# A change to a kernel

A Trainium2 kernel in raw Bass. Each change is traced through the code before it is run; then its result is given, and at the end why.

## The inputs

From the reference program:

~~~python
kernel_name = 'mk_decoder_preln_d1_seqx_r4_1e4f9d'
~~~

The reference program's inputs, by name, type and shape:

~~~text
x: float32 [2, 512, 1024]
ctx_4096: float32 [2, 1024, 1024]
L0_attn_q_codes: int32 [1024, 4096]
L0_attn_q_scales: float32 [8, 4096]
L0_attn_k_codes: int32 [1024, 1024]
L0_attn_k_scales: float32 [8, 1024]
L0_attn_v_codes: int32 [1024, 1024]
L0_attn_v_scales: float32 [8, 1024]
L0_attn_o_codes: int32 [4096, 1024]
L0_attn_o_scales: float32 [32, 1024]
L0_xattn_x1_scale: float32 [1]
L0_xattn_x1_zp: float32 [1]
L0_xattn_x2_scale: float32 [1]
L0_xattn_x2_zp: float32 [1]
L0_ffn_weight: float32 [1024, 1024]
~~~

## The kernel

This version passes the check below. Parts that the changes do not touch are left out, as marked.

~~~python
from contextlib import ExitStack
import numpy as np
import concourse.bass as bass
from concourse import mybir
ALU = mybir.AluOpType
ACT = mybir.ActivationFunctionType
AX_X = mybir.AxisListType.X
F32 = mybir.dt.float32
F16 = mybir.dt.float16
BF16 = mybir.dt.bfloat16
I32 = mybir.dt.int32
P = 128
B, S, D = 2, 512, 1024
NH, NKV, HD, GS = 32, 8, 128, 128
RF = NH // NKV
TT = B * S // P
TB = S // P
KB = D // P
CTX = 1024
NB = D // S
# ... lines 21 to 37 left out
CHUNK = 8 * PIECE
KV_STREAM = 4 * 8
SLOTS = B * RF
N_SLOTS = NKV * SLOTS
FIRST_PIECES = 2 * B
N_CUT = NH * B
STREAM_FIRST = KV_STREAM + FIRST_PIECES
NEXT_FROM = SLOTS // 2
Q_AHEAD = 2
K_TILES = B * NKV
V_TILES = 2 * TT
K_RING = 4
K_BY_ACT = 2
K_BY_DVE = KB - K_BY_ACT
K_ALONE = 2
V_ALONE = 4
V_STAGES = 8
V_HERE = V_TILES - 2
BESIDE = ([("V", i) for i in range(V_ALONE, V_HERE - 1)] + [("Q", b) for b in range(B)] + [("V", V_HERE - 1)])
PAIRS = K_TILES - K_ALONE
Q_PAIR = 11
def beside_from(n):
    return n * len(BESIDE) // PAIRS
def v_over(x):
    return [BESIDE[j][1] for j in range(beside_from((x - 1) * KB) // KB, beside_from(x * KB) // KB)
            if x and BESIDE[j][0] == "V"]
K_PLACE = [0, 4, 1, 5, 2, 6, 3, 7]
V_CUT_AT = {x: (8 + 2 * x, 9 + 2 * x) for x in range(4)}
Q_CUT_AT = {x: x - 8 for x in range(8, 8 + FIRST_PIECES)}
ABS_FROM = 3
ABS_AT = {x: (2 * (x - ABS_FROM), 2 * (x - ABS_FROM) + 1) for x in range(ABS_FROM, ABS_FROM + KB)}
TABLE_AT = 6
# ... lines 70 to 76 stand in the diff
H3_BY_PE = 2
I1_BY_PE = 3
WF_PAIRS = KB // 2
WF_UNITS = WF_PAIRS * KB
WF_W = 2 * P
WF_FROM = (NKV - WF_PAIRS + 1) * SLOTS
def wf_late(p):
    if p < KB:
        return p
    return p - WF_FROM + KB - 1 if p > WF_FROM else None
def wf_early(p):
    if p < KB:
        return p + 1 if p + 1 < KB else None
    return p - WF_FROM + KB if p >= WF_FROM else None
def wf_loads(p):
    if p == 0:
        return [1, 2]
    if p < KB:
        return [p + 2]
    u = p - WF_FROM + KB + 1
    return [u] if p > WF_FROM and u < WF_UNITS else []
TWO_FROM = N_UNITS - CB
LATE_UNITS = range(2, UNITS)
def slot_pieces(i, first, last):
    h, b = divmod(i, B)
    out = [("O", b, h)]
    if not (first if i < NEXT_FROM else last):
        out.append(("Q", (h + 2) % RF, b))
    return list(enumerate(out))
def q_index(g, i):
    if isinstance(g, int) and g == 0 and i < NEXT_FROM:
        return STREAM_FIRST + i
    return g * (2 * SLOTS) + (STREAM_FIRST + 2 * i + 1)
def o_index(g, i):
    if isinstance(g, int) and g == 0 and i < NEXT_FROM:
        return STREAM_FIRST + NEXT_FROM + i
    if isinstance(g, int) and g == NKV - 1 and i >= NEXT_FROM:
        return g * (2 * SLOTS) + STREAM_FIRST + NEXT_FROM + i
    return g * (2 * SLOTS) + (STREAM_FIRST + 2 * i)
# ... lines 116 to 123 left out
TURN_BLOCKS = 3 * TURN_STEP + TB
# ... lines 125 to 128 left out
def build(nc, x_in, ctx_in, codes, scales, q_scales, q_scalars, ffn_w, rope_cos, rope_sin, ident_in, mask_in, out):
    with ExitStack() as ctx:
# ... lines 131 to 156 left out
        stats = sb("stats", [P, LN_AT_ONCE, NB, 6], F32)
# ... lines 158 to 175 left out
        o_table = work16[:, ao_w + 2 * TURN_W:ao_w + 2 * TURN_W + 2 * N_SLOTS * UNITS].bitcast(F32).rearrange(
            "p (s c) -> p s c", c=UNITS)
# ... lines 178 to 230 left out
        def x1_rows(t, h=None):
            c0, c1 = (0, CB) if h is None else (h * UNITS, (h + 1) * UNITS)
# ... lines 233 to 238 left out
        def h_bank(t):
            return (side_ps, score_ps, proj_ps, side_ps)[t] if t < TB else side_ps
# ... lines 241 to 248 left out
        def col_ps(b, h):
            return [q_ps, score_ps[:, 0, :], score_ps[:, 1, :], q_ps][b * NB + h]
# ... lines 251 to 299 left out
        q_summed = sem("q_summed")
# ... lines 301 to 304 left out
        exp_done = sem("exp_done")
# ... lines 306 to 324 left out
        col_summed = sem("col_summed")
        cc_ready = sem("cc_ready")
# ... lines 327 to 375 left out
        def unit_of(i, k):
            h, b = divmod(i, B)
            return h + b, (0 if b else UNITS) + k
        def score_bank(i, u):
            return (3 * i + u) % 2
        def known(n):
            return isinstance(n, int)
# ... lines 383 to 388 left out
        def ctx_half(g, i):
            q = (g - 1) * SLOTS + i
# ... lines 391 to 394 left out
        def _(sp):
# ... lines 396 to 452 left out
            def next_pieces(g, i):
                p = g * SLOTS + i
                after = (g, i + 1) if i + 1 < SLOTS else (g + 1, 0)
# ... lines 456 to 458 left out
                if not (known(p) and p + 1 >= N_SLOTS):
# ... lines 460 to 463 left out
            def turn(p):
                for l, done in ((0, prob_hi), (1, prob_lo)):
                    for part, (qa, qz) in enumerate(TURN_PARTS):
                        sp.wait_ge(v_done, V_HERE)
# ... lines 468 to 486 left out
            def body(g, with_ctx=False):
                for i in range(SLOTS):
                    p = g * SLOTS + i
                    next_pieces(g, i)
                    if known(p):
                        if p == 0:
                            sp.wait_ge(v_done, V_HERE)
# ... lines 494 to 498 left out
                    if known(p) and p == N_SLOTS - 1:
                        sp.wait_ge(q_done, N_SLOTS)
# ... lines 501 to 532 left out
        def _(pe):
# ... lines 534 to 537 left out
            def k_group(m, kb):
                n, head, b = m * KB + kb, m % NKV, m // NKV
                if kb == 0:
                    pe.wait_ge(h_ready, 2 * TB * (b + 1))
# ... lines 542 to 551 left out
                for l in range(2):
                    mm = pe.matmul(k_bank(n), k_codes(head, kb), hT[:, l, kb, b * S:(b + 1) * S],
                                   start=l == 0, stop=l == 1)
                mm.then_inc(k_done, 1)
            def v_group(i, kb):
# ... lines 557 to 562 left out
                mm = three_products(proj_ps[:, i % 2, :], lambda l: hT[:, l, kb, j * P:(j + 1) * P],
                                    lambda l: v_weights[c][:, l, kb * PIECE:(kb + 1) * PIECE], kb == 0, kb == KB - 1)
                if kb == KB - 1:
                    mm.then_inc(v_done, 1)
            def turn_h(t):
                pe.wait_ge(norm_ready, t + 1)
                if t >= TB - 1:
                    pe.wait_ge(h_ready, 2 if t == TB - 1 else 2 * t)
                for u in range(2):
                    for k in range(4):
                        mm = pe.transpose(h_bank(t)[:, u, k * P:(k + 1) * P],
                                          hn[:, t % 4, (4 * u + k) * P:(4 * u + k + 1) * P], ident[:, :])
                    mm.then_inc(h_turned, 1)
            def turn_k_rows():
                pe.wait_ge(k_rows_landed, 16)
                for c in range(KB // 2):
                    mm = pe.transpose(out_ps[:, 0, c * KV_STREAM:(c + 1) * KV_STREAM], k_rows[:, c * P:(c + 1) * P],
                                      ident[0:KV_STREAM, 0:KV_STREAM])
                mm.then_inc(k_rows_turned, 1)
            def turn_scales():
                pe.wait_ge(scale_rows_landed, 16)
                pe.wait_ge(h_ready, 2 * TT)
                for c in range(UNITS):
                    mm = pe.transpose(pv_ps[:, c * P:(c + 1) * P], scale_rows[:, c * P:(c + 1) * P], ident[:, :])
                mm.then_inc(scale_rows_turned, 1)
            def q_part(g, i, kbs):
                h, b = divmod(i, B)
                p = g * SLOTS + i
                if kbs[0] == 0:
                    pe.wait_ge(piece_done, g * SLOTS + (2 * h + 2))
# ... lines 593 to 596 left out
                    elif known(p) and p <= FIRST_PIECES:
                        pe.wait_ge(q_summed, (1, 1, 3)[p - 2])
                    else:
                        pe.wait_ge(q_summed, p)
                for kb in kbs:
                    mm = three_products(q_bank(p), lambda l: w_a[:, l, (h % RING * KB + kb) * P:(h % RING * KB + kb + 1) * P],
                                        lambda l: hT[:, l, kb, b * S:(b + 1) * S], kb == 0, kb == KB - 1)
                if kbs[-1] == KB - 1:
                    mm.then_inc(q_done, 1)
# ... lines 606 to 608 left out
            for t in range(1, TB):
# ... lines 610 to 615 left out
            turn_h(TB)
            for kb in range(KB):
                v_group(2, kb)
            turn_h(TB + 1)
            for kb in range(KB):
                k_group(1, kb)
                if kb == 3:
                    turn_h(TB + 2)
# ... lines 624 to 637 left out
            def v_blocks(a, z):
                for n in range(a, z):
                    v_group(V_HERE + n // KB, n % KB)
            def scores(p, i, g, u):
                b, r = i % B, score_bank(i, u)
                if u == 0:
# ... lines 644 to 647 left out
                    if known(p) and p == O_LAG:
                        pe.wait_ge(k_ready, K_TILES)
                    pe.wait_ge(q_ready, p + 1)
                if not (known(p) and 3 * p + u < 2):
                    pe.wait_ge(exp_done, p * 3 + (u - 1))
                for qb, off in SCORE_UNITS[u]:
# ... lines 654 to 659 left out
                    mm = pe.matmul(o, q[1], k[0], start=False, stop=True)
                mm.then_inc(s_done[u], 1)
            def weigh(p, i, g):
                b = i % B
                pe.wait_ge(prob_turned, p * TURNED + TURNED)
                if known(p) and p == 0:
                    pe.wait_ge(v_ready, V_HERE)
                else:
                    pe.wait_ge(ao_ready, p)
                order = [(0, 0, 0), (0, 0, 1)] + [(kb, l, m) for kb in range(1, TB) for l, m in ((0, 0), (0, 1), (1, 0))]
                for kb, l, m in order + [(0, 1, 0)]:
                    at = kb + kb * TURN_STEP
                    mm = pe.matmul(pv_ps[:, kb * P:S],
                                   v_sb[:, bass.ds(g, 1), l, b * TB + kb, :].rearrange("p a d -> p (a d)"),
                                   probT[:, m, at:kb + (TB - 1) * TURN_STEP + 1:TURN_STEP, :],
                                   start=(kb, l, m) == (0, 0, 0), stop=(kb, l, m) == (0, 1, 0))
                mm.then_inc(pv_done, 1)
            def o_unit(p, i, k):
# ... lines 678 to 683 left out
                if known(p) and p == O_LAG and k < 2:
                    pe.wait_ge(*((v_ready, V_TILES), (q_summed, FIRST_PIECES))[k])
                else:
                    pe.wait_ge(o_added, p * UNITS + (k - O_BACK - 1))
                for b in range(B):
                    for l in range(2):
                        mm = pe.matmul(o[:, b, :], o_codes[:, h % RING, cb * P:(cb + 1) * P],
                                       ao[:, h % 2, l, b * S:(b + 1) * S], start=l == 0, stop=l == 1)
                mm.then_inc(o_done, 1)
            def slot(g, i):
                p = g * SLOTS + i
                prev = (g, i - 1) if i else (g - 1, SLOTS - 1)
                ahead = (g, i + Q_AHEAD) if i < SLOTS - Q_AHEAD else (g + 1, i + Q_AHEAD - SLOTS)
                has_prev = not (known(p) and p == 0)
                has_ahead = not (known(p) and p >= N_SLOTS - Q_AHEAD)
                has_o = not (known(p) and p < O_LAG)
                if known(p) and p == N_SLOTS - 1:
# ... lines 701 to 706 left out
                    column_sums(0, 0)
# ... lines 708 to 710 left out
                    o_unit(N_SLOTS, 0, 0)
                    o_unit(N_SLOTS, 0, 1)
                    return
                v_at = V_SLOTS[p] if known(p) and p < O_LAG else None
# ... lines 715 to 719 left out
                if has_o and not (known(p) and p == O_LAG):
                    o_unit(p - 1, prev[1], 3)
                scores(p, i, g, 1)
                if v_at:
                    v_blocks(v_at[2], v_at[3])
                if has_o:
                    o_unit(p, i, 0)
                if has_ahead:
                    q_part(*ahead, range(0, 1))
                scores(p, i, g, 2)
                if has_ahead:
                    q_part(*ahead, range(1, 3))
                if v_at:
                    v_blocks(v_at[3], v_at[4])
                if has_o:
                    o_unit(p, i, 1)
                if has_ahead:
                    q_part(*ahead, range(3, KB))
                if has_o:
                    o_unit(p, i, 2)
                if has_prev:
                    weigh(p - 1, prev[1], prev[0])
            def two_units(b, k):
                n = TWO_FROM + b * UNITS + k
                if b == 0 and k % 2 == 0:
                    pe.wait_ge(o_codes_done, N_SLOTS - 1 + k // 2)
                if k == 0:
                    pe.wait_ge(ao_ready, (NH - 1) * B + b + 1)
                if b and k < 2:
                    pe.wait_ge(y_copied, k + 2)
                else:
                    pe.wait_ge(o_added, n - 1)
                for x in range(2):
                    for l in range(2):
                        mm = pe.matmul(o_banks[n % 2][:, x, :],
# ... lines 755 to 770 stand in the diff
                    pe.wait_ge(o_joined, len(LATE_UNITS))
                if t >= 2:
                    pe.wait_ge(*((x1_first, 1) if t == 2 else (y_copied, t - 2)))
                for c in range(CB):
                    mm = pe.transpose(o_banks[t % 2][:, c // UNITS, c % UNITS * P:(c % UNITS + 1) * P],
                                      x_acc[:, c, t * P:(t + 1) * P], ident[:, :])
                mm.then_inc(y_turned, 1)
            def turn_i1(t):
                pe.wait_ge(i1_ready, t + 1)
                if t == 0:
                    pe.wait_ge(cc_ready, B * NB)
                if t >= 1:
                    pe.wait_ge(i1T_ready, t)
                i1_ps = q_ps.bitcast(BF16)
                for k in range(KB):
                    mm = pe.transpose(i1_ps[:, k * P:(k + 1) * P], i1[:, t % 2, k * P:(k + 1) * P], ident_b[:, :])
                mm.then_inc(i1_turned, 1)
            def cross(t, halves=range(NB)):
                b = t // TB
                if t < I1_BY_PE:
                    pe.wait_ge(i1T_ready, t + 1)
                else:
                    pe.wait_ge(i1_by_dma[t % 2], 16 * ((t - I1_BY_PE) // 2 + 1))
                for h in halves:
                    if t >= 1:
                        pe.wait_ge(x2_ready, 2 * t - 1 + h)
                    for k in range(KB):
                        mm = pe.matmul(score_ps[:, h, :], i1_T[:, t % 2, k, :],
                                       i2_tile(b * KB + k)[:, h * S:(h + 1) * S],
                                       start=(k == 0), stop=(k == KB - 1))
                    mm.then_inc(xat_done, 1)
            def turn_h3(t):
                pe.wait_ge(h3_ready, t + 1)
                for u in range(2):
# ... lines 805 to 808 left out
                    for k in range(4):
                        mm = pe.transpose(out_ps[:, u, k * P:(k + 1) * P],
                                          h3[t % 2][:, (4 * u + k) * P:(4 * u + k + 1) * P], ident[:, :])
                    mm.then_inc(h3_turned, 1)
            def dense(t):
                if t == 0:
                    pe.wait_ge(wf_turned, 2 * 16 * WF_UNITS)
                for h in range(NB):
                    if t >= 1:
                        pe.wait_ge(y_ready, 2 * t - 1 + h)
                    if t >= H3_BY_PE:
                        for k in range(KB):
                            if h == 0 and k % 4 == 0:
                                pe.wait_ge(h3_up_turned[t % 2][k // 4], 16 * ((t - H3_BY_PE) // 2 + 1))
                            for l in range(2):
                                pe.matmul(proj_ps[:, h, :], h3_T[:, t % 2, 0, k, :],
                                          bw_pair(k // 2, l)[:, k % 2, h * S:(h + 1) * S], start=(k, l) == (0, 0), stop=False)
                        if h == 0:
                            pe.wait_ge(h3_low_turned[t % 2], 16 * ((t - H3_BY_PE) // 2 + 1))
                        for k in range(KB):
                            mm = pe.matmul(proj_ps[:, h, :], h3_T[:, t % 2, 1, k, :],
                                           bw_pair(k // 2, 0)[:, k % 2, h * S:(h + 1) * S], start=False, stop=k == KB - 1)
                        mm.then_inc(ffn_done, 1)
                        continue
                    for k in range(KB):
                        if h == 0 and k % 4 == 0:
                            pe.wait_ge(h3_split, 2 * t + 1 + k // 4)
                        mm = three_products(proj_ps[:, h, :], lambda l: h3_T[:, t % 2, l, k, :],
                                            lambda l: bw_pair(k // 2, l)[:, k % 2, h * S:(h + 1) * S], k == 0, k == KB - 1)
                        if t == 0 and k == 3:
                            turn_i1(h + 1)
                    mm.then_inc(ffn_done, 1)
                    if t == 0 and h == 0:
                        cross(1)
            def body(g, with_ctx=False):
# ... lines 844 to 866 stand in the diff
                if t < H3_BY_PE:
                    turn_h3(t)
                if 0 < t < TT - 1:
                    cross(t + 1)
                dense(t)
        @block.scalar
        def _(act):
            act.dma_start(ident[:, :], ident_in).then_inc(const_landed, 16)
            act.dma_start(swapped[:, 0:P], mask_in).then_inc(const_landed, 16)
            n_root = [0]
            def next_roots(k, c0=0):
                n_root[0] += 1
                act.wait_ge(var_ready, n_root[0])
                act.activation(root[:, 1, c0:c0 + k], root[:, 0, c0:c0 + k], ACT.Sqrt).then_inc(root_ready, 1)
            def piece(n, r, region, up, free):
                w, col = region
                act.wait_ge(piece_scaled, n + 1)
                act.wait_ge(*free)
                act.activation(w[:, 0, col:col + PIECE], stage_s[:, r, :], ACT.Copy, scale=up)\
                    .then_inc(piece_hi, 1)
            def swap(src, done):
                act.activation(swapped[0:64, :], src[64:128, :], ACT.Copy)
                act.activation(swapped[64:128, :], src[0:64, :], ACT.Copy).then_inc(done, 1)
            def h_part(t):
                for u in range(2):
                    act.wait_ge(h_turned, 2 * t + u + 1)
                    act.activation(hT[:, 0, 4 * u:4 * u + 4, t * P:(t + 1) * P],
                                   h_bank(t)[:, u, :].rearrange("p (k t) -> p k t", k=4), ACT.Copy, scale=H_UP)\
                        .then_inc(h_hi, 1)
            def v_scales(m):
                act.wait_ge(v_landed[m % V_STAGES], 32 * (m // V_STAGES + 1))
                act.activation(v_scaled_in(m), v_scaled_in(m), ACT.Copy, scale=W_UP).then_inc(v_up, 1)
# ... lines 899 to 907 left out
            def k_swap(m):
# ... lines 909 to 911 left out
                if m == K_TILES - 2:
                    act.wait_ge(q_summed, 1)
# ... lines 914 to 927 left out
            def v_evict(i):
                act.wait_ge(v_done, i + 1)
                act.activation(v_part(i, 0), proj_ps[:, i % 2, :].rearrange("p (h d) -> p h d", h=RF), ACT.Copy,
                               scale=1.0 / (H_UP * W_UP)).then_inc(v_hi_done, 1)
            def q_swap(p):
# ... lines 933 to 935 left out
                if not (known(p) and p == 0):
                    act.wait_ge(q_summed, p)
                swap(q_bank(p), q_swapped)
            def q_hi(p):
                act.wait_ge(q_summed, p + 1)
# ... lines 941 to 943 left out
            def exps(p, i, u):
# ... lines 945 to 952 left out
                ins.then_inc(exp_done, 1)
            def o_cut(p, i):
                h, b = divmod(i, B)
                act.wait_ge(o_landed[i % 2], p * 8 + (16 - 8 * (i % 2)))
                if known(p) and p == 0:
                    act.wait_ge(v_done, V_HERE)
                if not (known(p) and p < RING * B):
                    act.wait_ge(o_done, p * UNITS - O_BACK)
# ... lines 961 to 972 left out
            def ao_part(p, i):
                h, b = divmod(i, B)
                act.wait_ge(pv_done, p + 1)
                if not (known(p) and p < 2 * B):
                    act.wait_ge(o_done, p * UNITS + (-UNITS * b - CB))
                act.activation(ao[:, h % 2, 0, b * S:(b + 1) * S], pv_ps, ACT.Copy, scale=O_UP / P_UP)\
                    .then_inc(ao_hi, 1)
# ... lines 980 to 994 left out
                    act.wait_ge(wf_split, u)
                act.activation(diff, raw, ACT.Sign).then_inc(wf_signed, 1)
            def wf_upper(u):
                act.wait_ge(wf_added, u + 1)
                if u >= 1:
                    act.wait_ge(wf_turned, 2 * 16 * u)
                act.activation(wf_halves[:, 0, :], wf_place(u)[1], ACT.Copy, scale=F_UP).then_inc(wf_hi, 1)
            def slot(g, i, with_ctx=False):
                p = g * SLOTS + i
                has_prev = not (known(p) and p == 0)
                has_next = not (known(p) and p >= N_SLOTS - 1)
                has_ahead = not (known(p) and p >= N_SLOTS - Q_AHEAD)
                has_piece = not (known(p) and p + FIRST_PIECES >= N_CUT)
                if with_ctx:
                    q, dst = ctx_half(g, i)
                    tile = ctx_rows[bass.ds((g - 1) * 4 + i // 2, 1), :, (i % 2) * S:(i % 2 + 1) * S]
                    act.wait_ge(ctx_free, q + 1)
                    act.dma_start(ctx_raw[:, :], tile.rearrange("a p n -> (a p) n")).then_inc(ctx_landed, 16)
                if known(p) and p == 1:
                    late_swaps()
                if known(p) and p == 2:
                    late_upper()
                exps(p, i, 0)
                if has_next:
                    q_hi(p + 1)
                exps(p, i, 1)
                if known(p) and wf_late(p) is not None:
                    wf_upper(wf_late(p))
                if with_ctx:
                    act.wait_ge(ctx_landed, q * 16 + 16)
                    act.activation(ctx_raw[:, :], ctx_raw[:, :], ACT.Identity, scale=scal[:, 5:6],
                                   bias=scal[:, 3:4]).then_inc(ctx_scaled, 1)
# ... lines 1027 to 1032 stand in the diff
                if with_ctx:
                    act.wait_ge(ctx_clipped, q + 1)
                    act.activation(ctx_raw[:, :], ctx_raw[:, :], ACT.Copy, bias=ROUND).then_inc(ctx_rounded, 1)
                if has_ahead:
                    q_swap(p + Q_AHEAD)
                if known(p) and p == N_SLOTS - 1:
                    prob_split(p, 1)
                    o_cut(p, i)
                    column_part(0, 0)
                    ao_part(p - 1, i - 1)
                    return
                if has_prev:
# ... lines 1045 to 1052 stand in the diff
            def q_first(n):
                heads = (n // B + 1) * 2
                piece(n, n % 2, q_region(n), Q_UP, (k_done, KB * (NKV + heads)))
            next_roots(2, 0)
            act.dma_start(cos_t[:, :], rope_cos).then_inc(rope_landed, 16)
            act.dma_start(sin_t[:, :], rope_sin).then_inc(rope_landed, 16)
            act.dma_start(scal[:, 0:4], q_scalars.broadcast_to([P, 4])).then_inc(scal_landed, 16)
            next_roots(2, 2)
            h_part(0)
            v_scales(0)
            h_part(1)
            v_scales(1)
            v_upper(0)
            h_part(2)
            v_scales(2)
            v_upper(1)
            h_part(3)
            v_scales(3)
            v_upper(2)
            v_scales(4)
            k_evict(0, 0)
            k_evict(0, 1)
            v_upper(3)
            v_scales(5)
            v_upper(4)
            v_scales(6)
            v_upper(5)
            v_scales(7)
            v_upper(6)
            v_upper(7)
            next_roots(2, 0)
            v_evict(0)
            h_part(4)
            next_roots(2, 2)
            v_evict(1)
# ... lines 1088 to 1090 left out
            v_evict(2)
# ... lines 1092 to 1095 left out
            v_evict(3)
            h_part(7)
            for x in range(PAIRS):
                m = K_ALONE + x
                cut, ahead = V_CUT_AT.get(x, ()), ABS_AT.get(x, ())
                for n in v_over(x):
                    v_evict(n)
# ... lines 1103 to 1132 left out
            v_evict(V_HERE - 1)
            wf_sign(0)
            def body(g, with_ctx=False):
                for i in range(SLOTS):
                    slot(g, i, with_ctx)
            def column_part(b, h):
                act.wait_ge(col_summed, b * NB + h + 1)
                act.activation(cc[:, b, h * S:(h + 1) * S], col_ps(b, h), ACT.Identity, scale=scal[:, 6:7],
                               bias=scal[:, 10:11]).then_inc(cc_ready, 1)
# ... lines 1142 to 1152 left out
            def x1_sum(t):
# ... lines 1154 to 1157 left out
                if t == 0:
                    act.wait_ge(prob_turned, TURNED * N_SLOTS)
# ... lines 1160 to 1163 left out
                act.activation(i1[:, t % 2, :], xn[t % 2], ACT.Copy, bias=0.0 if t < 2 else -(ROUND + Q_MID),
                               accum_out=sums[:, 4 + t % 2:5 + t % 2]).then_inc(i1_ready, 1)
            def o_scale(k):
                n = TWO_FROM + UNITS + k
                act.wait_ge(o_done, n + 1)
                for x in range(2):
                    cb = 2 * k + x
                    ins = act.activation(late_unit(k)[:, x, :], o_banks[n % 2][:, x, :], ACT.Copy,
                                         scale=o_now[:, (NH - 1) % 2, cb:cb + 1])
                ins.then_inc(o_scaled, 1)
            def i1_T_part(t):
                act.wait_ge(i1_turned, t + 1)
                if t == 0:
                    act.wait_ge(pv_done, N_SLOTS)
                act.activation(i1_T[:, t % 2, :, :].rearrange("p k t -> p (k t)"),
                               q_ps.bitcast(BF16), ACT.Copy).then_inc(i1T_ready, 1)
            def h3_part(t):
                for u in range(2):
                    act.wait_ge(h3_turned, 2 * t + u + 1)
                    act.activation(h3_T[:, t % 2, 0, 4 * u:4 * u + 4, :],
                                   out_ps[:, u, :].rearrange("p (k t) -> p k t", k=4), ACT.Copy, scale=H_UP)\
                        .then_inc(h3_hi, 1)
            def h3_high(t):
                act.wait_ge(h3_ready, t + 1)
                for u in range(2):
                    if t > H3_BY_PE:
                        act.wait_ge(h3_up_turned[(t - 1) % 2][u], 16 * ((t - 1 - H3_BY_PE) // 2 + 1))
                    act.activation(h3_halves[:, 0, u * S:(u + 1) * S], h3[t % 2][:, u * S:(u + 1) * S], ACT.Copy, scale=H_UP)\
                        .then_inc(h3_upper, 1)
            each_group(act, body)
            act.preload_act_table(ACT.Sqrt)
            wf_upper(WF_UNITS - 1)
# ... lines 1196 to 1209 stand in the diff
            y_copy(5)
            next_roots(3)
            y_copy(6)
            y_copy(7)
            for t in range(TT):
                more = t + 2 < TT
                if 0 < t < I1_BY_PE - 1:
                    i1_T_part(t + 1)
                if t:
                    next_roots(2 if more else 1)
                if t >= H3_BY_PE:
                    h3_high(t)
                if t == 0:
                    h3_part(t)
                    x1_scale(1)
                if more:
                    x1_scale(t + 2)
                if t == 0:
                    x1_sum(1)
                    i1_T_part(1)
                if more:
                    x1_round(t + 2)
                if 0 < t < H3_BY_PE:
                    h3_part(t)
                if more:
                    x1_sum(t + 2)
        @block.gpsimd
        def _(pool):
            def sine(swap_done, n, done):
                pool.wait_ge(swap_done, n + 1)
                pool.tensor_tensor(swapped[:, :], swapped[:, :], sin_t[:, :], ALU.mult).then_inc(done, 1)
            def norm(qb):
# ... lines 1242 to 1313 left out
            def body(g, with_ctx=False):
                for i in range(SLOTS):
                    p = g * SLOTS + i
                    if with_ctx:
                        q = (g - 1) * SLOTS + i
# ... lines 1319 to 1321 left out
                    if not (known(p) and p >= N_SLOTS - 1):
                        pool.wait_ge(q_done, p + 1)
                        q_lo(p + 1)
                    pool.wait_ge(v_done, V_HERE)
# ... lines 1326 to 1328 left out
                    if with_ctx:
                        pool.wait_ge(v_done, V_HERE)
# ... lines 1331 to 1334 left out
                    pool.wait_ge(v_done, V_HERE)
# ... lines 1336 to 1338 left out
                    if not (known(p) and p >= N_SLOTS - Q_AHEAD):
# ... lines 1340 to 1368 left out
        def _(dve):
# ... lines 1370 to 1375 left out
            def row_stats(c, t, rows=x1_rows):
                for h in range(NB):
                    ins = dve.bn_stats(stats[:, c, h, :], rows(t, h))
                return ins
            def row_roots(k, last, c0=0, between=lambda: None):
                cs = slice(c0, c0 + k)
                then_own(last)
                for c in range(c0, c0 + k):
                    ins = dve.bn_aggr(mean_var[:, c, :], stats[:, c, :, :])
                then_own(ins)
                dve.tensor_scalar(root[:, 0, cs], mean_var[:, cs, 1], EPS, None, ALU.add).then_inc(var_ready, 1)
                between()
                n_root[0] += 1
                dve.wait_ge(root_ready, n_root[0])
                then_own(dve.reciprocal(root[:, 2, cs], root[:, 1, cs]))
                then_own(dve.tensor_tensor(root[:, 3, cs], root[:, 2, cs], root[:, 0, cs], ALU.mult))
                then_own(dve.tensor_tensor(root[:, 3, cs], root[:, 3, cs], root[:, 2, cs], ALU.mult))
                then_own(dve.tensor_scalar(root[:, 3, cs], root[:, 3, cs], -0.5, 1.5, ALU.mult, ALU.add))
                then_own(dve.tensor_tensor(root[:, 3, cs], root[:, 3, cs], root[:, 2, cs], ALU.mult))
# ... lines 1395 to 1448 left out
            def v_rest(i):
                dve.wait_ge(v_hi_done, i + 1)
                dve.scalar_tensor_tensor(v_part(i, 1), proj_ps[:, i % 2, :].rearrange("p (h d) -> p h d", h=RF),
                                         1.0 / (H_UP * W_UP), v_part(i, 0), ALU.mult, ALU.subtract).then_inc(v_ready, 1)
            def h_stats(t):
                dve.wait_ge(x_landed[t], 16)
                last_stats[0] = row_stats(t % TB, t, lambda t, h: x_acc[:, t, h * S:(h + 1) * S])
            last_stats = [None]
            def h_norm(t):
                if t >= TB:
                    dve.wait_ge(h_turned, 2 * (t - TB) + 2)
                normalise(hn[:, t % TB, :], x_acc[:, t, :], t % TB).then_inc(norm_ready, 1)
# ... lines 1461 to 1474 left out
            row_roots(2, last_stats[0], 0, lambda: h_stats(2))
# ... lines 1476 to 1478 left out
            row_roots(2, last_stats[0], 2)
# ... lines 1480 to 1496 left out
            row_roots(2, last_stats[0], 0, lambda: v_scale(7))
# ... lines 1498 to 1501 left out
            v_rest(0)
            h_stats(7)
            row_roots(2, last_stats[0], 2, lambda: k_add(0, 5))
# ... lines 1505 to 1508 left out
            v_rest(1)
# ... lines 1510 to 1513 left out
            v_rest(2)
# ... lines 1515 to 1519 left out
            v_rest(3)
# ... lines 1521 to 1535 left out
            def q_sum(p):
# ... lines 1537 to 1542 left out
                dve.tensor_tensor(rot[:, :], q_bank(p), swapped[:, :], ALU.add).then_inc(q_summed, 1)
            def scale_table():
                dve.wait_ge(scale_rows_turned, 1)
                turned = pv_ps.rearrange("p (c r) -> p r c", c=UNITS)
# ... lines 1547 to 1562 left out
            for x in range(PAIRS):
                m = K_ALONE + x
                cut = V_CUT_AT.get(x, ())
                for n in v_over(x):
                    v_rest(n)
# ... lines 1568 to 1596 left out
            v_rest(V_HERE - 1)
# ... lines 1598 to 1608 left out
            def o_scales(g, i, last=None):
# ... lines 1610 to 1613 left out
                dve.tensor_copy(o_now[:, of[1] % 2, :],
                                o_table[:, bass.ds(of[0] * SLOTS + of[1] * B, B), :].rearrange("p s c -> p (s c)"))\
                    .then_inc(o_now_ready, 1)
                return j
            def o_add(p, i, k):
                h, cb = unit_of(i, k)
                dve.wait_ge(o_done, p * UNITS + (k + 1 - O_BACK))
# ... lines 1621 to 1623 left out
                if known(p) and p < O_LAG + B:
# ... lines 1625 to 1628 left out
            def add_two(b, k):
                dve.wait_ge(o_done, TWO_FROM + b * UNITS + k + 1)
                u = o_banks[k % 2]
                for x in range(2):
                    y, cb = x_acc[:, 2 * k + x, b * S:(b + 1) * S], 2 * k + x
                    ins = dve.scalar_tensor_tensor(y, u[:, x, :], o_now[:, (NH - 1) % 2, cb:cb + 1], y, ALU.mult, ALU.add)
                ins.then_inc(o_added, 1)
            def ao_rest(p, i):
                h, b = divmod(i, B)
                dve.wait_ge(ao_hi, p + 1)
                dve.scalar_tensor_tensor(ao[:, h % 2, 1, b * S:(b + 1) * S], pv_ps, O_UP / P_UP,
                                         ao[:, h % 2, 0, b * S:(b + 1) * S], ALU.mult, ALU.subtract)\
                    .then_inc(ao_ready, 1)
            def slot(g, i):
                p = g * SLOTS + i
                has_prev = not (known(p) and p == 0)
                has_next = not (known(p) and p >= N_SLOTS - 1)
                has_ahead = not (known(p) and p >= N_SLOTS - Q_AHEAD)
                has_o = not (known(p) and p < O_LAG)
                has_piece = not (known(p) and p + FIRST_PIECES >= N_CUT)
                n = p + FIRST_PIECES
                if known(p) and p == N_SLOTS - 1:
# ... lines 1651 to 1657 left out
                    dve.wait_ge(exp_done, p * 3 + 2)
                    dve.reciprocal(row_inv[:, 0:3], row_sum[:, 0:3]).then_inc(inv_ready[0], 1)
                    dve.wait_ge(exp_done, p * 3 + 3)
# ... lines 1661 to 1667 left out
                    ao_rest(p - 1, i - 1)
                    for k in range(UNITS):
                        o_add(N_SLOTS, 0, k)
# ... lines 1671 to 1673 left out
                    j = o_scales(g, i)
                if i or known(p):
                    maxima(p, i, 0)
                if known(p) and p == 0:
                    wf_difference(0)
                if has_next:
                    q_sum(p + 1)
                if not (i or known(p)):
                    maxima(p, i, 0)
                if has_o and not (known(p) and p == O_LAG):
                    o_add(p - 1, (i - 1) % SLOTS, 3)
                maxima(p, i, 1)
                if has_o:
                    if i % B:
                        dve.wait_ge(o_now_ready, j)
                    o_add(p, i, 0)
                maxima(p, i, 2)
                if known(p) and p < 3:
                    (late_join, late_sum, late_lower)[p]()
                dve.wait_ge(exp_done, p * 3 + 2)
                dve.reciprocal(row_inv[:, 0:3], row_sum[:, 0:3]).then_inc(inv_ready[0], 1)
                if has_piece:
                    piece_scale(n, i % 2)
                dve.wait_ge(exp_done, p * 3 + 3)
                dve.reciprocal(row_inv[:, 3:4], row_sum[:, 3:4]).then_inc(inv_ready[1], 1)
                if known(p) and wf_late(p) is not None:
                    wf_lower(wf_late(p))
                if has_piece:
                    piece_lo(n, i % 2, q_region(i), Q_UP)
                if has_o:
                    o_add(p, i, 1)
                if known(p) and wf_early(p) is not None:
# ... lines 1706 to 1717 stand in the diff
            def x1_part():
                dve.wait_ge(y_turned, 1)
                dve.wait_ge(xs_landed[0], 16)
                y = o_banks[0][:, :, :].rearrange("p h (k t) -> p (h k) t", t=P)
                dve.tensor_tensor(x1_rows(0), y, by_block(xs[:, 0, :]), ALU.add).then_inc(x1_first, 1)
            def x1_stats(c, t):
                dve.wait_ge(*((x1_ready, t) if t else (x1_first, 1)))
                return row_stats(c, t)
            def x1_norm(t, c):
                normalise(by_block(xn[t % 2]), x1_rows(t), c).then_inc(x1_normed, 1)
            def x1_quant(t):
                dve.wait_ge(x1_scaled, t + 1)
                then_own(dve.tensor_scalar(xn[t % 2], xn[t % 2], 0.0, ROUND, ALU.max, ALU.add))
                dve.tensor_scalar(xn[t % 2], xn[t % 2], ROUND + QMAX, ROUND + Q_MID,
                                  ALU.min, ALU.subtract).then_inc(x1_shifted, 1)
            def x2_part(t, between=lambda: None):
                b = t // TB
# ... lines 1735 to 1744 stand in the diff
                for h in range(NB):
                    x1 = x1_rows(t, h)
                    ins = dve.scalar_tensor_tensor(x1, by_block((rot, swapped)[h][:, :]), scal[:, 9:10], x1,
                                                   ALU.mult, ALU.add)
                then_own(ins)
            def h3_norm(t):
                normalise(by_block(h3[t % 2]), x1_rows(t), 0).then_inc(h3_ready, 1)
            def h3_lo(t):
                for u in range(2):
                    dve.wait_ge(h3_hi, 2 * t + u + 1)
                    dve.scalar_tensor_tensor(h3_T[:, t % 2, 1, 4 * u:4 * u + 4, :],
                                             out_ps[:, u, :].rearrange("p (k t) -> p k t", k=4), H_UP,
                                             h3_T[:, t % 2, 0, 4 * u:4 * u + 4, :],
                                             ALU.mult, ALU.subtract).then_inc(h3_split, 1)
            def h3_low(t):
                dve.wait_ge(h3_upper, 2 * (t - H3_BY_PE) + 2)
                if t > H3_BY_PE:
                    dve.wait_ge(h3_low_turned[(t - 1) % 2], 16 * ((t - 1 - H3_BY_PE) // 2 + 1))
                dve.scalar_tensor_tensor(h3_halves[:, 1, :], h3[t % 2], H_UP, h3_halves[:, 0, :],
                                         ALU.mult, ALU.subtract).then_inc(h3_lower, 1)
            def y_part(t, h):
                dve.wait_ge(ffn_done, 2 * t + h + 1)
                x2 = x1_rows(t, h)
                dve.scalar_tensor_tensor(x2, by_block(proj_ps[:, h, :]), 1.0 / (H_UP * F_UP), x2, ALU.mult, ALU.add)\
                    .then_inc(y_ready, 1)
            each_group(dve, body)
            for k in range(UNITS):
# ... lines 1772 to 1783 stand in the diff
            x2_part(0, lambda: x1_stats(2, 2))
            row_roots(3, row_stats(0, 0))
            h3_norm(0)
            for t in range(TT):
                more = t + 2 < TT
                if t:
                    x2_part(t)
                    last = row_stats(0, t)
                if more and t:
                    last = x1_stats(1, t + 2)
                if t:
                    row_roots(2 if more else 1, last)
                    h3_norm(t)
                if t == 0:
                    x1_norm(1, 1)
                    h3_lo(t)
                    x1_norm(2, 2)
                    x1_quant(1)
                elif more:
                    x1_norm(t + 2, 1)
                if t:
                    y_part(t - 1, 0)
                if t >= H3_BY_PE:
                    h3_low(t)
                if t:
                    y_part(t - 1, 1)
                if 0 < t < H3_BY_PE:
                    h3_lo(t)
            y_part(TT - 1, 0)
            y_part(TT - 1, 1)
def _pairs_apart(w):
    r, n = w.shape
    return w.reshape(r, n // HD, HD // 2, 2).transpose(0, 1, 3, 2).reshape(r, n)
def _stream(q, k, v, o, rows):
# ... lines 1818 to 1828 left out
    for g in range(NKV):
        for i in range(SLOTS):
# ... lines 1831 to 1874 left out
~~~

## The check

Each version is built for the chip and then run in the instruction-level simulator with its race detector on. The run must end, and the outputs must be finite and agree with the reference within bounds. A version can fail by a data race, a semaphore race, a deadlock, NaN or inf, wrong values, a read of memory that it has not written, or a refusal by the build. The simulator fills memory that was never written with NaN and refuses most reads of bytes that still belong to an earlier tile.

## Change 1, to the kernel above

~~~diff
--- before.py
+++ after.py
@@ -70,7 +70,7 @@
 CB = D // P
 UNITS = CB // B
 O_LAG = 3
-V_SLOTS = [(0, 2, 2, 4, 6), (6, 6, 7, 9, 11), (11, 11, 12, 14, 16)]
+V_SLOTS = [(0, 2, 3, 5, 7), (7, 7, 8, 10, 12), (12, 12, 13, 16, 16)]
 O_BACK = UNITS * O_LAG
 N_UNITS = NH * CB
 RING = 2
@@ -755,16 +755,18 @@
                                        o_codes[:, (NH - 1) % RING, (2 * k + x) * P:(2 * k + x + 1) * P],
                                        ao[:, (NH - 1) % 2, l, b * S:(b + 1) * S], start=l == 0, stop=l == 1)
                 mm.then_inc(o_done, 1)
-            def column_sums(b, h):
+            def column_sums(b, h, ks=range(KB)):
                 if (b, h) == (0, 0):
                     pe.wait_ge(scal_ready, 1)
                     pe.wait_ge(ctx_free, 2 * B * KB + 1)
-                pe.wait_ge(*[(q_summed, N_SLOTS), (exp_done, 3 * N_SLOTS - 1), (exp_done, 3 * N_SLOTS), (cc_ready, 1)]
-                           [b * NB + h])
-                for k in range(KB):
+                if ks[0] == 0:
+                    pe.wait_ge(*[(q_summed, N_SLOTS), (exp_done, 3 * N_SLOTS - 1), (exp_done, 3 * N_SLOTS), (cc_ready, 1)]
+                               [b * NB + h])
+                for k in ks:
                     mm = pe.matmul(col_ps(b, h), ones_b[:, :], i2_tile(b * KB + k)[:, h * S:(h + 1) * S],
                                    start=(k == 0), stop=(k == KB - 1))
-                mm.then_inc(col_summed, 1)
+                if ks[-1] == KB - 1:
+                    mm.then_inc(col_summed, 1)
             def turn_y(t):
                 pe.wait_ge(o_added, N_UNITS - UNITS if t < TB else N_UNITS - len(LATE_UNITS))
                 if t >= TB:
@@ -844,23 +846,31 @@
                 for i in range(SLOTS):
                     slot(g, i)
             each_group(pe, body)
-            column_sums(0, 1)
+            column_sums(0, 1, range(0, 3))
             o_unit(N_SLOTS, 0, 2)
-            column_sums(1, 0)
+            column_sums(0, 1, range(3, 5))
             o_unit(N_SLOTS, 0, 3)
-            for k in range(UNITS):
-                two_units(0, k)
-            for t in range(TB):
-                turn_y(t)
+            column_sums(0, 1, range(5, KB))
+            two_units(0, 0)
+            column_sums(1, 0, range(0, 2))
+            two_units(0, 1)
+            column_sums(1, 0, range(2, 4))
+            two_units(0, 2)
+            column_sums(1, 0, range(4, 6))
+            two_units(0, 3)
+            column_sums(1, 0, range(6, KB))
+            turn_y(0)
+            turn_y(1)
             weigh(N_SLOTS - 1, SLOTS - 1, NKV - 1)
+            turn_y(2)
+            turn_y(3)
             column_sums(1, 1)
             two_units(1, 0)
             two_units(1, 1)
+            two_units(1, 2)
             turn_i1(0)
-            two_units(1, 2)
-            cross(0, (0,))
             two_units(1, 3)
-            cross(0, (1,))
+            cross(0)
             for t in range(TB, TT):
                 turn_y(t)
             for t in range(TT):
@@ -1027,6 +1037,8 @@
                 exps(p, i, 2)
                 if has_piece:
                     q_cut(p, i)
+                if known(p) and 0 < p < O_LAG:
+                    v_evict(V_HERE + p - 1)
                 if known(p) and wf_early(p) is not None:
                     wf_sign(wf_early(p))
                 prob_split(p, 0)
@@ -1045,8 +1057,6 @@
                     ao_part(p - 1, (i - 1) % SLOTS)
                 prob_split(p, 1)
                 o_cut(p, i)
-                if known(p) and 0 < p < O_LAG:
-                    v_evict(V_HERE + p - 1)
                 if with_ctx:
                     act.wait_ge(ctx_rounded, q + 1)
                     act.activation(dst, ctx_raw[:, :], ACT.Copy, bias=-(ROUND + Q_MID)).then_inc(ctx_free, 1)
@@ -1196,14 +1206,14 @@
             column_part(0, 1)
             column_part(1, 0)
             y_copy(1)
+            ao_part(N_SLOTS - 1, SLOTS - 1)
             next_roots(1)
             y_copy(2)
             y_copy(3)
-            ao_part(N_SLOTS - 1, SLOTS - 1)
             x1_scale(0)
-            column_part(1, 1)
             x1_sum(0)
             i1_T_part(0)
+            column_part(1, 1)
             for u in LATE_UNITS:
                 o_scale(u)
             y_copy(4)
@@ -1706,12 +1716,12 @@
                     wf_difference(wf_early(p))
                 if has_o:
                     o_add(p, i, 2)
+                if known(p) and 0 < p < O_LAG:
+                    v_rest(V_HERE + p - 1)
                 if has_ahead:
                     q_cos(p + Q_AHEAD)
                 if has_prev:
                     ao_rest(p - 1, (i - 1) % SLOTS)
-                if known(p) and 0 < p < O_LAG:
-                    v_rest(V_HERE + p - 1)
             def body(g, with_ctx=False):
                 for i in range(SLOTS):
                     slot(g, i)
@@ -1735,10 +1745,10 @@
                 dve.wait_ge(i1_ready, t + 1)
                 then_own(dve.tensor_tensor(sums[:, 6:7], sums[:, 4 + t % 2:5 + t % 2], scal[:, 7:8], ALU.mult))
                 for h in range(NB):
+                    if h:
+                        between()
                     dve.wait_ge(xat_done, 2 * t + h + 1)
                     y = (rot, swapped)[h][:, :]
-                    if h:
-                        between()
                     dve.scalar_tensor_tensor(y, score_ps[:, h, :], sums[:, 6:7], cc[:, b, h * S:(h + 1) * S],
                                              ALU.add, ALU.add).then_inc(x2_ready, 1)
                 dve.wait_ge(x2_ready, 2 * t + 2)
@@ -1772,12 +1782,11 @@
                 add_two(0, k)
             x1_part()
             wf_lower(WF_UNITS - 1)
-            row_roots(1, x1_stats(0, 0))
+            row_roots(1, x1_stats(0, 0), 0, lambda: ao_rest(N_SLOTS - 1, SLOTS - 1))
             dve.wait_ge(prob_lo[1], N_SLOTS)
             x1_norm(0, 0)
-            ao_rest(N_SLOTS - 1, SLOTS - 1)
+            add_two(1, 0)
             x1_quant(0)
-            add_two(1, 0)
             add_two(1, 1)
             x1_stats(1, 1)
             dve.wait_ge(cc_ready, B * NB)
~~~

### Trace

1. Hunks in order.
 - `V_SLOTS`: the spread of the 16 late V blocks over slots 0 to 2; touches `proj_ps` banks 0 and 1 and `v_done`.
 - `column_sums`: gains `ks`. The bank wait applies only when `ks[0] == 0`, the increment of `col_summed` only when `ks[-1] == KB - 1`.
 - PE tail: column sums interleaved with `o_unit`/`two_units`; `weigh` between `turn_y(1)` and `turn_y(2)`; `two_units(1, 2)` ahead of `turn_i1(0)`; `cross(0)` in one piece after `two_units(1, 3)`.
 - ACT slot: `v_evict` moves ahead of `wf_sign` and `prob_split(p, 0)`.
 - ACT tail: `ao_part` ahead of `next_roots(1)`; `column_part(1, 1)` moves from before `x1_sum(0)` to after `i1_T_part(0)`.
 - DVE slot: `v_rest` ahead of `q_cos` and `ao_rest`.
 - DVE `x2_part`: `between()` ahead of the `xat_done` wait.
 - DVE tail: `ao_rest` runs as `between` of `row_roots`; `add_two(1, 0)` ahead of `x1_quant(0)`.

2. V blocks. V_TILES = 16, V_HERE = 14, KB = 8, so blocks 0..7 are tile 14 (`proj_ps` bank 0) and 8..15 are tile 15 (bank 1). Slot 0 ends at 7, slot 1 runs 7 to 12, slot 2 runs 12 to 16, assuming the left-out lines use entries 0 to 2 in order. The boundaries join, so every block is issued once. Block 7 raises `v_done` to 15 in slot 1. It is the range (7, 8), ahead of the printed `v_blocks(v_at[2], v_at[3])`, which issues (8, 10). In slot 2 that printed call issues (13, 16) before `scores(p, i, g, 2)`, raising `v_done` to 16. The final (16, 16) is empty and harmless.

3. Does the earlier `v_evict` make a cycle? On ACT it follows `exps(p, i, 2)`. The PE issues the last block of the tile before `scores` unit 2 in both slots, so `act.wait_ge(v_done, i + 1)` depends on nothing later on ACT. On DVE, `v_rest` waits for `v_hi_done`. ACT reaches it after `exps(2)` and `q_cut`, and the DVE's part of those (`maxima`, `piece_scale`, `piece_lo`) is issued earlier in the same slot. `wf_difference` also stays ahead of `v_rest`. No cycle shows.

4. The split `column_sums`. For (0, 1) the ranges 0..2, 3..4 and 5..7 cover eight blocks, with `start` at k = 0, `stop` at k = 7 and one increment. For (1, 0) the ranges are 0..1, 2..3, 4..5 and 6..7. `col_ps` gives `score_ps[:, 0, :]` and `score_ps[:, 1, :]`. The last scores of slot i = 7 use banks (21+u) % 2 = 1, 0, 1. The first range waits for `exp_done` 3N-1 before bank 0 and 3N before bank 1, so both are free when opened. Interleaved matmuls go to `o_banks`. The Trainium skill's page on PSUM limits the clearing of a starting matmul to its own bank, so an open group in another bank keeps its bits. The lines that define `o_banks` are left out.

5. `weigh` and `ao_part`. The PE issues `turn_y(0)`, `turn_y(1)`, then `weigh(63, ...)`, raising `pv_done` to 64. ACT does `y_copy(1)`, whose need is presumably the turn of block 1, then `ao_part`, which waits for `pv_done` 64. The DVE does `x1_part` (`y_turned` 1), then the stats, then raises `var_ready`, then `between`: `ao_rest` waits for `ao_hi` 64. ACT's `ao_part` precedes `next_roots(1)`, so `ao_rest` does not depend on the root. After it, `var_ready` is already raised and ACT gives `root_ready`. The new order closes without a cycle. `turn_y(2)` waits for `x1_first` 1 and `turn_y(3)` for `y_copied` 1, both produced before any block.

6. Units of batch 1. `two_units(1, 0)` waits for `ao_ready` 31*2+2 = 64 and `y_copied` 2; `two_units(1, 1)` waits for `y_copied` 3. ACT has `y_copy(2)` and `y_copy(3)` before `x1_scale(0)`. `two_units(1, 2)` has n = TWO_FROM + 6 and waits for `o_added` TWO_FROM + 5, given by `add_two(1, 0)`, now ahead of `x1_quant(0)`. `two_units(1, 3)` needs TWO_FROM + 6 from `add_two(1, 1)`, behind `x1_quant(0)`, which waits for `x1_scaled` 1 from ACT's `x1_scale(0)`. That is available.

7. Does the new place of `column_part(1, 1)` still satisfy its waiters? `cc_ready` is raised in `column_part` only, as far as printed: (0, 0) in the last slot, then (0, 1) and (1, 0) at the head of the ACT tail. That makes 3. The fourth is (1, 1). The PE's `turn_i1(0)` contains, unchanged:
 `if t == 0: pe.wait_ge(cc_ready, B * NB)`, with B * NB = 2 * 2 = 4.
 This wait guards `q_ps`, shared by `col_ps(1, 1)` and `i1_ps = q_ps.bitcast(BF16)`.

8. ACT now runs `x1_scale(0)`, `x1_sum(0)`, `i1_T_part(0)`, `column_part(1, 1)`. The third begins with `act.wait_ge(i1_turned, t + 1)`, that is 1. `i1_turned` is raised by `mm.then_inc(i1_turned, 1)` at the end of `turn_i1`. The first call of it is `turn_i1(0)`; the others, `turn_i1(h + 1)` inside `dense(0)`, lie later on the PE. So ACT at `i1_T_part(0)` waits for the PE's `turn_i1(0)`; the PE waits there for `cc_ready` 4; `cc_ready` stands at 3 and its fourth increment is behind ACT's wait. The Trainium skill's page on TensorE calls ACT a strict FIFO, and each engine has one instruction stream, so neither wait can be passed. The cycle closes on every schedule.

9. Could the fourth increment come from elsewhere? The DVE only waits on it (`dve.wait_ge(cc_ready, B * NB)`). The printed ACT tail holds one call for each of the four pairs. No line of the diff relaxes the wait in `turn_i1`.

10. Remaining places. The `between()` move in `x2_part` places `x1_stats(2, 2)` before the wait for `xat_done`; it would wait for `x1_ready` 2, and is reached only after the DVE's own `cc_ready` 4 wait, so it is never reached. `cross(0)` waits for `i1T_ready` 1, also never given.

11. Weighing. The V moves, the split sums and the earlier `ao_rest` close on printed lines. No race was found before the stop, although some bank definitions are left out. The certain fault is the two-engine cycle between `i1_T_part(0)` ahead of `column_part(1, 1)` on ACT and `turn_i1(0)` on the PE. The forecast is that the run stops with ACT at `i1_turned` 0 of 1 and the PE at `cc_ready` 3 of 4.

Verdict before the run: it deadlocks (chance of passing: 2 in 100).

### Result

The version deadlocked.

~~~text
DeadlockException: Deadlock detected!
simulate(): machine quiescent with 43 timeline(s) still parked — deadlock:
  core 0 I-10069: parked on SemWait { wait: SyncWait { sync_type: semaphore, id: 187, ant_name: Some("o_scaled"), wait_mode: sem_ge_imm, wait_value: Some(1), wait_reg: None }, receive_overhead_ns: 35 }
  core 0 I-12491: parked on SemWait { wait: SyncWait { sync_type: semaphore, id: 197, ant_name: Some("cc_ready"), wait_mode: sem_ge_imm, wait_value: Some(4), wait_reg: None }, receive_overhead_ns: 11 }
  core 0 I-1251: parked on SemWait { wait: SyncWait { sync_type: semaphore, id: 249, ant_name: Some("y_ready"), wait_mode: sem_ge_imm, wait_value: Some(2), wait_reg: None }, receive_overhead_ns: 0 }
  core 0 I-5917: parked on SemWait { wait: SyncWait { sync_type: semaphore, id: 197, ant_name: Some("cc_ready"), wait_mode: sem_ge_imm, wait_value: Some(4), wait_reg: None }, receive_overhead_ns: 29 }
[cut]
~~~

## Trying a fix

Step 8 found this fault. Two printed timelines are parked on `cc_ready` for 4, matching its stalled fourth increment; the waits for `o_scaled` 1 and `y_ready` 2 are downstream. The message is cut before any `i1_turned` wait. `column_part(1, 1)` must precede `i1_T_part(0)`, though it may still follow `x1_sum(0)`.

~~~diff
--- before.py
+++ after.py
@@ -1213,6 +1213,6 @@
             x1_scale(0)
             x1_sum(0)
+            column_part(1, 1)
             i1_T_part(0)
-            column_part(1, 1)
             for u in LATE_UNITS:
                 o_scale(u)
~~~

`column_part(1, 1)` needs only the fourth `col_summed`, which the PE gives before `two_units(1, 0)`. `cc_ready` then reaches 4, `turn_i1(0)` runs and `i1_T_part(0)` follows. `x1_sum(0)` likely needs `x1_quant(0)`, whose `add_two(1, 0)` depends on a PE unit ahead of `turn_i1(0)`. No count or space changes. The deadlock may have hidden a race in `cross(0)`, but its printed waits close, so passing is likelier than not. Chance of passing: 80 in 100.

The patched version passed the check.

The run confirms that the move ends the deadlock and that no second fault shows in the simulator; the patched version was not run on a chip. The patch cures the fault and leaves the guard on `q_ps` in place. It gives up one part of the change, `column_part(1, 1)` after `i1_T_part(0)`, but keeps it after `x1_sum(0)`. The forecast's dependence of `x1_sum(0)` on `x1_quant(0)` rests on left-out lines, as its "likely" says.

## Why change 1 failed

The increment that completes a count must not stand behind a wait that is satisfied only after some engine has passed its own wait for that count. The rule comes from the semaphore waits in the code and from each engine's in-order stream. Before the change, `column_part(1, 1)` stood ahead of `x1_sum(0)` and `i1_T_part(0)`, and that ACT order protected the wait in `turn_i1(0)`.

A chip would hang as well (not run): the waits are real, and the Trainium skill's TensorE page calls ACT strict FIFO.

The trace in hindsight. The forecast was right, by the real cause. Step 8 decided it, on the count from step 7. One detail is false: step 9 says that the printed ACT tail holds one `column_part` call for each of the four pairs. The tail holds three, and the call for (0, 0) stands in the last slot, as step 7 has it. The count of four calls in all, and with it the conclusion, is unaffected.

Steps 2, 4 and 5 rested partly on left-out lines: the use of entries 0 to 2 of `V_SLOTS`, the definition of `o_banks`, and what `y_copy(1)` waits for (marked "presumably"). The patched version keeps the new V spread, the split column sums, the earlier `ao_rest` and the moved `between()`. Its pass shows no fault from them in the simulator, but proves none of these readings of left-out lines and nothing about the chip. The trace named no second fault, and the run showed none.

To carry over. When a call that makes the last increment of a semaphore is moved later in an engine's stream, list the waits it now stands behind, and check whether the engine that must satisfy them first waits, directly or through another engine, for that very count.
